# A change to a kernel

A Trainium2 kernel in raw Bass. Each change is traced through the code before it is run; then its result is given, and at the end why.

## The inputs

The reference program's inputs, by name, type and shape:

~~~text
x: float32 [6250, 96]
src: int32 [200000]
dst: int32 [200000]
edge_attr_32: float32 [200000, 32]
L0_gnn_W: float32 [96, 96]
L0_gnn_att_src: float32 [4, 24]
L0_gnn_att_dst: float32 [4, 24]
L0_gnn_gat_bias: float32 [96]
L0_gnn_proj_W: float32 [96, 96]
L0_gnn_proj_b: float32 [96]
L0_gnn_ln_g: float32 [96]
L0_gnn_ln_b: float32 [96]
L1_gnn_W1_msg: float32 [96, 96]
L1_gnn_W1_edge: float32 [32, 96]
L1_gnn_W1_root: float32 [96, 96]
L1_gnn_b1: float32 [96]
L1_gnn_W2_msg: float32 [96, 96]
L1_gnn_W2_edge: float32 [32, 96]
L1_gnn_W2_root: float32 [96, 96]
L1_gnn_b2: float32 [96]
L2_gnn_W1_l: float32 [96, 96]
L2_gnn_b1: float32 [96]
L2_gnn_W1_r: float32 [96, 96]
L2_gnn_W2_l: float32 [96, 96]
L2_gnn_b2: float32 [96]
L2_gnn_W2_r: float32 [96, 96]
L3_gnn_W1: float32 [96, 96]
L3_gnn_b1: float32 [96]
L3_gnn_W2: float32 [96, 96]
L3_gnn_b2: float32 [96]
L3_gnn_W3: float32 [96, 96]
L3_gnn_b3: float32 [96]
~~~

## The kernel

This version passes the check below. Parts that the changes do not touch are left out, as marked.

~~~python
from contextlib import ExitStack
import concourse.bass as bass
from concourse import mybir
P = 128
NODES = 6250
EDGES = 200000
DIM = 96
HEADS = 4
HDIM = DIM // HEADS
EDGE_DIM = 32
NB = -(-NODES // P)
NPAD = NB * P
LAST = NODES - (NB - 1) * P
GB = 7
NG = NB // GB
S = 8
T = -(-EDGES // (P * 2 * S)) * 2 * S
EPAD = P * T
ITERS = T // (2 * S)
HB = 16
HI = 64
HW = HDIM + 1
SW = HEADS * HW
W0 = SW + HEADS
BIG = 1e30
OUT_COLS = 256
F32 = mybir.dt.float32
I32 = mybir.dt.int32
BF16 = mybir.dt.bfloat16
ALU = mybir.AluOpType
ACT = mybir.ActivationFunctionType
AX = mybir.AxisListType
ATT, PROJ, MAX1, MAX2, MEAN1, MEAN2, GCN1, GCN2, GCN3 = range(9)
PHASE_COLS = [W0 + HEADS, DIM] + [2 * DIM] * 4 + [DIM] * 3
PASS_OF_PHASE = {ATT: 0, MAX1: 1, MAX2: 2, MEAN1: 3, MEAN2: 4, GCN1: 5, GCN2: 6, GCN3: 7}
MAX_PASSES = (1, 2)
def out_group_base(phase, kind):
    n = 0
    for f in range(9):
        if f == phase and kind == "rows":
            return n
        n += NG
        if f in PASS_OF_PHASE:
            if f == phase:
                return n
            n += NG
stage_base = out_group_base
def build(nc, x, src, dst, dst_before, edge_attr, att_W, att_src, att_dst, gat_bias, proj_WT, proj_b, ln_g, ln_b,
# ... lines 49 to 51 left out
    def sb(name, shape, dt=F32, stack=ctx):
        return stack.enter_context(nc.sbuf_tensor(name, shape, dt))
    def sem(name):
        return ctx.enter_context(nc.semaphore(name))
    table0 = nc.dram_tensor("table0", (NPAD, W0), F32, kind="Internal").ap()
    table = nc.dram_tensor("table", (NPAD, DIM), F32, kind="Internal").ap()
    hist0 = nc.dram_tensor("hist0", (EPAD, W0), F32, kind="Internal").ap()
    hist = nc.dram_tensor("hist", (EPAD, DIM), F32, kind="Internal").ap()
    ad_nodes = nc.dram_tensor("ad_nodes", (NPAD, HEADS), F32, kind="Internal").ap()
    ad_starts = nc.dram_tensor("ad_starts", (EPAD, HEADS), F32, kind="Internal").ap()
    last_row = nc.dram_tensor("last_row", (HI * P,), F32, kind="Internal").ap()
    start_row = nc.dram_tensor("start_row", (HI * P,), F32, kind="Internal").ap()
    X = sb("X", [P, NB, DIM])
    C = sb("C", [P, NB, DIM])
    TB = sb("TB", [P, NB * W0])
    TB0 = TB[:, :].rearrange("p (b w) -> p b w", w=W0)
    TBW = TB[:, 0:NB * DIM].rearrange("p (b w) -> p b w", w=DIM)
    EG = sb("EG", [P, NB * W0])
    EG0 = EG[:, :].rearrange("p (b w) -> p b w", w=W0)
    EGW = EG[:, 0:NB * DIM].rearrange("p (b w) -> p b w", w=DIM)
    ARENA = sb("ARENA", [P, T * HEADS])
    AD = ARENA[:, :].rearrange("p (t h) -> p t h", h=HEADS)
    ROWB = ARENA[:, 0:NPAD]
    R = ARENA[:, 0:NB * DIM].rearrange("p (b w) -> p b w", w=DIM)
    CQ = ARENA[:, 0:NB * W0].rearrange("p (b w) -> p b w", w=W0)
    SEL = sb("SEL", [P, NPAD])
    SRC = sb("SRC", [P, T], I32)
    same = sb("same", [P, T])
    reset = sb("reset", [P, T])
    G = sb("G", [P, 2, S * W0])
    H = sb("H", [P, 2, S * W0])
    G0 = G[:, :, :].rearrange("p s (k w) -> p s k w", w=W0)
    H0 = H[:, :, :].rearrange("p s (k w) -> p s k w", w=W0)
    GW = G[:, :, 0:S * DIM].rearrange("p s (k w) -> p s k w", w=DIM)
    HWD = H[:, :, 0:S * DIM].rearrange("p s (k w) -> p s k w", w=DIM)
    EA = sb("EA", [EDGE_DIM, 2, S, P])
    idx = sb("idx", [P, 2, S], I32)
    Zs = sb("Zs", [P, S, HEADS])
    Rm = sb("Rm", [P, S + 1, HEADS])
    EX = sb("EX", [P, 2, S, HEADS])
    U = sb("U", [P, SW])
    WR = sb("WR", [DIM, 9, 2 * DIM])
    WE = sb("WE", [EDGE_DIM, 2, DIM])
# ... lines 95 to 98 left out
    XT = sb("XT", [DIM, GB * P])
    STG = sb("STG", [P, GB * P])
# ... lines 101 to 108 left out
    whole = sb("whole", [P, 1])
# ... lines 110 to 123 left out
    rcnt = sb("rcnt", [P, NB])
    dis = sb("dis", [P, NB])
    nf = sb("nf", [P, NB])
    last_i = sb("last_i", [P, NB], I32)
    start_i = sb("start_i", [P, NB], I32)
    ADN = sb("ADN", [P, NB, HEADS])
    zself = sb("zself", [P, NB, HEADS])
    mx = sb("mx", [P, NB, HEADS])
    E3 = sb("E3", [P, 3, NB, HEADS])
    rden = sb("rden", [P, NB, HEADS])
    stat = sb("stat", [P, 2, NB])
    dst0 = sb("dst0", [P, 1], I32)
    F0 = sb("F0", [P, W0 + SW])
    QT = sb("QT", [SW, 4, P])
    Q = sb("Q", [P, W0])
    DST = C[:, :, :].rearrange("p b d -> p (b d)")[:, 0:T].bitcast(I32)
    PREV = C[:, :, :].rearrange("p b d -> p (b d)")[:, T:2 * T].bitcast(I32)
    HILO = C[:, :, :].rearrange("p b d -> p (b d)")[:, 2 * T:3 * T].bitcast(BF16)
    HIB, LOB = HILO[:, 0:T], HILO[:, T:2 * T]
    TMPI = EG[:, 0:T].bitcast(I32)
    OH = EG[:, T:T + HB * (HI + P)].bitcast(BF16)
    OHHI = OH[:, 0:2 * HB * HI].rearrange("p (s k m) -> p s k m", s=2, k=HB)
    OHLO = OH[:, 2 * HB * HI:2 * HB * (HI + P)].rearrange("p (s k m) -> p s k m", s=2, k=HB)
    psX = ctx.enter_context(nc.psum_tensor("psX", [P, 1024], F32))
    psO = ctx.enter_context(nc.psum_tensor("psO", [P, 2048], F32))
    psA = ctx.enter_context(nc.psum_tensor("psA", [P, 512], F32))
    psB = ctx.enter_context(nc.psum_tensor("psB", [P, 512], F32))
    OUTG = psO[:, 0:GB * OUT_COLS].rearrange("p (j c) -> p j c", c=OUT_COLS)
    ETERM = psO[:, :].rearrange("p (s b c) -> p s b c", s=2, b=2)
    psM = [psA, psB]
    inputs_loaded = sem("inputs_loaded")
    pads_zeroed = sem("pads_zeroed")
    consts_made = sem("consts_made")
    filled = sem("filled")
    weights_made = sem("weights_made")
    rows_ready = sem("rows_ready")
    staged = sem("staged")
    transposed = sem("transposed")
    xt_copied = sem("xt_copied")
    out_ready = sem("out_ready")
    out_used = sem("out_used")
    table_made = sem("table_made")
# ... lines 166 to 168 left out
    small_ready = sem("small_ready")
# ... lines 170 to 179 left out
    ad_scattered = sem("ad_scattered")
    ad_loaded = sem("ad_loaded")
    ad_first = sem("ad_first")
    gathered_of = [[sem(f"gathered{s}_passes{c}") for s in range(2)] for c in range(0, 8, 4)]
    idx_ready = [sem("idx_ready0"), sem("idx_ready1")]
    block_done = [sem("block_done0"), sem("block_done1")]
    hist_stored = [sem("hist_stored0"), sem("hist_stored1")]
    ea_loaded = [sem("ea_loaded0"), sem("ea_loaded1")]
# ... lines 188 to 193 left out
    end_free = sem("end_free")
    turn = {e: sem(f"turn_{e}") for e in ("pe", "act", "dve", "pool")}
# ... lines 196 to 198 left out
    N_INPUTS = 0
    block = ctx.enter_context(nc.Block())
    vec_rows = [proj_b, ln_g, ln_b, m1_b, m2_b, s1_b, s2_b, g1_b, g2_b, g3_b]
    PB, LG, LB, B_M1, B_M2, B_S1, B_S2, B_G1, B_G2, B_G3 = range(10)
# ... lines 203 to 218 left out
    ALL_LOADED = 16 * len(input_loads)
    @block.gpsimd
    def _(pool):
        nc.gpsimd.memset(ident[:, :], 0.0).then_inc(turn["pool"], 1)
        nc.gpsimd.memset(upper[:, :], 1.0).then_inc(turn["pool"], 1)
        pool.wait_ge(turn["pool"], 2)
        nc.gpsimd.affine_select(out=ident[:, :], in_=ident[:, :], compare_op=ALU.not_equal, fill=1.0, base=0,
                                pattern=[[-1, P]], channel_multiplier=1).then_inc(consts_made, 1)
        nc.gpsimd.affine_select(out=upper[:, :], in_=upper[:, :], compare_op=ALU.is_gt, fill=0.0, base=0,
                                pattern=[[1, HI]], channel_multiplier=-1).then_inc(consts_made, 1)
        nc.gpsimd.iota(iota_i[:, :], pattern=[[1, P]], base=0, channel_multiplier=0).then_inc(consts_made, 1)
        nc.gpsimd.iota(bound_i[:, :], pattern=[[0, 1]], base=T, channel_multiplier=T).then_inc(consts_made, 1)
        pool.wait_ge(node_idx, 1)
        pool.wait_ge(ad_made, 1)
        pool.wait_ge(starts_zeroed, 16)
        for b in range(NB):
            pool.indirect_dma_start(out=ad_starts, out_offset=bass.IndirectOffsetOnAxis(ap=start_i[:, b:b + 1], axis=0),
                                    in_=ADN[:, b, :], in_offset=None,
                                    bounds_check=EPAD - 1, oob_is_err=False).then_inc(ad_scattered, 16)
        pool.wait_ge(ad_stored, 16)
        pool.wait_ge(ad_loaded, 16)
        pool.indirect_dma_start(out=AD[:, 0, :], out_offset=None, in_=ad_nodes,
                                in_offset=bass.IndirectOffsetOnAxis(ap=dst0[:, 0:1], axis=0)).then_inc(ad_first, 16)
        for q in range(8):
            tab = table0 if q == 0 else table
            rec = hist0 if q == 0 else hist
            width = W0 if q == 0 else DIM
            pool.wait_ge(table_stored, 16 * NG * (q + 1))
            with pool.Fori(0, ITERS) as i:
                for s in range(2):
                    pool.wait_ge(idx_ready[s], i + (q * ITERS + 1))
                    pool.sem_inc(turn["pool"], 1)
                    pool.wait_ge(block_done[s], i + (q * ITERS + 1))
                    pool.sem_inc(turn["pool"], 1)
                    for k in range(S):
                        pool.indirect_dma_start(
                            out=G[:, s, k * width:(k + 1) * width], out_offset=None, in_=tab,
                            in_offset=bass.IndirectOffsetOnAxis(ap=idx[:, s, k:k + 1], axis=0)).then_inc(
                                gathered_of[q // 4][s], 16)
            pool.wait_ge(hist_stored[0], 32 + 16 * ITERS * (q + 1))
            pool.wait_ge(hist_stored[1], 32 + 16 * ITERS * (q + 1))
            pool.wait_ge(end_free, q + 1)
            for b in range(NB):
                pool.indirect_dma_start(
                    out=EG[:, b * width:(b + 1) * width], out_offset=None, in_=rec,
                    in_offset=bass.IndirectOffsetOnAxis(ap=last_i[:, b:b + 1], axis=0)).then_inc(end_gathered, 16)
    @block.sync
    def _(sp):
        sp.wait_ge(pads_zeroed, 1)
        for a, b in input_loads:
# ... lines 269 to 278 left out
        def store_table(q):
            tab = (table0 if q == 0 else table).rearrange("(b p) w -> p b w", p=P)
            tv = TB0 if q == 0 else TBW
            with sp.Fori(0, NG) as g:
                sp.wait_ge(table_made, g + (q * NG + 1))
                sp.dma_start(tab[:, bass.ds(g * GB, GB), :], tv[:, bass.ds(g * GB, GB), :]).then_inc(table_stored, 16)
        def edge_pass(q):
            rec = hv0 if q == 0 else hv
            width = W0 if q == 0 else DIM
            if q in MAX_PASSES:
                for s in range(2):
                    if q == MAX_PASSES[1]:
                        sp.wait_ge(eterm_ready[s], ITERS)
                    sp.dma_start(EA[:, s, :, :], ea[:, s * S:(s + 1) * S, :]).then_inc(ea_loaded[s], 16)
            def store(i, s):
                sp.wait_ge(block_done[s], i + (q * ITERS + 2))
                sp.dma_start(rec[:, bass.ds(i * (2 * S * width) + s * S * width, S * width)],
                             H[:, s, 0:S * width]).then_inc(hist_stored[s], 16)
            if q in MAX_PASSES:
                n0 = MAX_PASSES.index(q) * ITERS
                with sp.Fori(0, ITERS - 1) as i:
                    for s in range(2):
                        store(i, s)
                        sp.wait_ge(eterm_ready[s], i + (n0 + 1))
                        sp.dma_start(EA[:, s, :, :], ea[:, bass.ds(i * (2 * S) + (s * S + 2 * S), S), :]).then_inc(ea_loaded[s], 16)
                for s in range(2):
                    sp.wait_ge(block_done[s], (q + 1) * ITERS + 1)
                    sp.dma_start(rec[:, (T - 2 * S + s * S) * width:(T - 2 * S + s * S + S) * width],
                                 H[:, s, 0:S * width]).then_inc(hist_stored[s], 16)
            else:
                with sp.Fori(0, ITERS) as i:
                    for s in range(2):
                        store(i, s)
# ... lines 312 to 317 left out
        sp.wait_ge(ends_stored, 32)
        sp.dma_start(ROWB, last_row[0:NPAD].partition_broadcast(P)).then_inc(rowb_loaded, 16)
        sp.wait_ge(rowb_used, 1)
        sp.dma_start(ROWB, start_row[0:NPAD].partition_broadcast(P)).then_inc(rowb_loaded, 16)
        sp.wait_ge(rowb_used, 2)
        sp.wait_ge(ad_scattered, 16 * NB)
        sp.dma_start(ARENA[:, :], ad_starts.rearrange("(p t) h -> p (t h)", p=P)).then_inc(ad_loaded, 16)
        for q in range(8):
            if q > 0:
                store_table(q)
            edge_pass(q)
        sp.wait_ge(rows_ready, 9)
        sp.dma_start(out[0:(NB - 1) * P, :].rearrange("(b p) d -> p b d", p=P), X[:, 0:NB - 1, :]).then_inc(out_stored, 16)
        sp.dma_start(out[(NB - 1) * P:NODES, :], X[0:LAST, NB - 1, :]).then_inc(out_stored, 16)
        sp.wait_ge(out_stored, 32)
    @block.tensor
    def _(pe):
        def node_phase(f):
            cols = PHASE_COLS[f]
            base = out_group_base(f, "rows")
            with pe.Fori(0, NG) as g:
                pe.wait_ge(staged, g + (stage_base(f, "rows") + 1))
                pe.sem_inc(turn["pe"], 1)
                for j in range(GB):
                    mm = pe.transpose(psX[0:DIM, j * P:(j + 1) * P], STG[:, j * DIM:(j + 1) * DIM], ident[:, :])
                mm.then_inc(transposed, 1)
                pe.wait_ge(xt_copied, g + (f * NG + 1))
                pe.sem_inc(turn["pe"], 1)
                pe.wait_ge(out_used, g + (base + 1))
                pe.sem_inc(turn["pe"], 1)
                for j in range(GB):
                    mm = pe.matmul(OUTG[:, j, 0:cols], XT[:, j * P:(j + 1) * P], WR[:, f, 0:cols], start=True, stop=True)
                mm.then_inc(out_ready, 1)
        def edge_terms(q):
            n0 = MAX_PASSES.index(q) * ITERS
            pe.wait_ge(out_used, out_group_base({1: MAX1, 2: MAX2}[q], "carry") + 1)
            with pe.Fori(0, ITERS) as i:
                for s in range(2):
                    pe.wait_ge(ea_loaded[s], i * 16 + 16 * (n0 + 1))
                    pe.sem_inc(turn["pe"], 1)
                    pe.wait_ge(block_done[s], i + (q * ITERS + 1))
                    pe.sem_inc(turn["pe"], 1)
                    for k in range(S):
                        mm = pe.matmul(ETERM[:, s, k // 4, (k % 4) * DIM:(k % 4 + 1) * DIM], EA[:, s, k, :],
                                       WE[:, n0 // ITERS, :], start=True, stop=True)
                    mm.then_inc(eterm_ready[s], 1)
        small = [0]
        def carries(f, q):
            def wait_small():
                small[0] += 1
                pe.wait_ge(small_ready, small[0])
            wait_small()
            if q == 0:
                pe.transpose(psA[0:SW, 0:P], F0[:, 0:SW], ident[:, :])
                pe.transpose(psA[0:SW, P:2 * P], F0[:, W0:W0 + SW], ident[:, :]).then_inc(small_done, 1)
                wait_small()
                pe.transpose(psB[:, 0:SW], QT[:, 2, :], ident[0:SW, 0:SW])
                pe.transpose(psB[:, P:P + SW], QT[:, 0, :], ident[0:SW, 0:SW]).then_inc(small_done, 1)
            else:
                pe.transpose(psA[0:DIM, 0:P], HWD[:, 1, S - 1, :], ident[:, :]).then_inc(small_done, 1)
                wait_small()
                pe.transpose(psB[:, 0:DIM], QT[0:DIM, 0, :], ident[0:DIM, 0:DIM]).then_inc(small_done, 1)
            wait_small()
            width = W0 if q == 0 else DIM
            base = out_group_base(f, "carry")
            with pe.Fori(0, NG) as g:
                pe.wait_ge(out_used, g + (base + 1))
                pe.sem_inc(turn["pe"], 1)
                pe.wait_ge(staged, g + (stage_base(f, "carry") + 1))
                pe.sem_inc(turn["pe"], 1)
                for j in range(GB):
                    mm = pe.matmul(OUTG[:, j, 0:width], STG[:, j * P:(j + 1) * P], Q[:, 0:width],
                                   start=True, stop=True)
                mm.then_inc(out_ready, 1)
        pe.wait_ge(consts_made, 4)
        pe.wait_ge(weights_made, 1)
        node_phase(ATT)
        with pe.Fori(0, T // (2 * HB)) as i:
            for s in range(2):
                pe.wait_ge(onehots[s], i + 1)
                for k in range(HB):
                    mm = pe.matmul(psM[s][0:HI, 0:P], OHHI[:, s, k, :], OHLO[:, s, k, :], start=(k == 0), stop=(k == HB - 1))
                mm.then_inc(counted[s], 1)
        small[0] += 1
        pe.wait_ge(small_ready, small[0])
# ... lines 403 to 412 left out
        for b in range(NB):
            mm = pe.matmul(psB[:, b:b + 1], SEL[:, b * P:(b + 1) * P], ones[:, 0:1], start=True, stop=True)
        mm.then_inc(small_done, 1)
        carries(ATT, 0)
        node_phase(PROJ)
        for f in (MAX1, MAX2, MEAN1, MEAN2, GCN1, GCN2, GCN3):
            q = PASS_OF_PHASE[f]
            node_phase(f)
            if q in MAX_PASSES:
                edge_terms(q)
            carries(f, q)
    @block.scalar
    def _(act):
        def node_phase(f):
            rowsrc = X if f in (ATT, MAX1, MEAN1, GCN1) else C
            if f > 0:
                act.wait_ge(rows_ready, f)
            act.wait_ge(out_ready, stage_base(f, "rows")) if f > 0 else None
            act.sem_inc(turn["act"], 1)
            with act.Fori(0, NG) as g:
                nc.scalar.copy(STG[:, 0:GB * DIM].rearrange("p (j d) -> p j d", d=DIM),
                               rowsrc[:, bass.ds(g * GB, GB), :]).then_inc(staged, 1)
                act.wait_ge(transposed, g + (f * NG + 1))
                if f == PROJ:
                    nc.scalar.activation(XT[:, :], psX[0:DIM, 0:GB * P], ACT.Identity, bias=gbT[:, 0:1]).then_inc(xt_copied, 1)
                else:
                    nc.scalar.copy(XT[:, :], psX[0:DIM, 0:GB * P]).then_inc(xt_copied, 1)
        def edge_pass(q):
            with act.Fori(0, ITERS - 1) as i:
                for s in range(2):
                    if q == 0:
                        act.wait_ge(exp_in, i * 2 + (s + 1))
                        nc.scalar.activation(EX[:, :, :, :], EX[:, :, :, :], ACT.Exp).then_inc(exp_done, 1)
                    act.wait_ge(gathered_of[q // 4][s], i * (16 * S) + 16 * S * (q % 4 * ITERS + 1))
                    act.sem_inc(turn["act"], 1)
                    nc.scalar.copy(idx[:, s, :], SRC[:, bass.ds(i * (2 * S) + (2 * S + s * S), S)]).then_inc(idx_ready[s], 1)
            for s in range(2):
                if q == 0:
                    act.wait_ge(exp_in, 2 * (ITERS - 1) + s + 1)
                    nc.scalar.activation(EX[:, :, :, :], EX[:, :, :, :], ACT.Exp).then_inc(exp_done, 1)
                if q < 7:
                    act.wait_ge(gathered_of[q // 4][s], 16 * S * ITERS * (q % 4 + 1))
                    nc.scalar.copy(idx[:, s, :], SRC[:, s * S:(s + 1) * S]).then_inc(idx_ready[s], 1)
        def carries(f):
            with act.Fori(0, NG) as g:
                act.wait_ge(out_ready, g + stage_base(f, "carry"))
                act.sem_inc(turn["act"], 1)
                nc.scalar.copy(STG[:, :], SEL[:, bass.ds(g * (GB * P), GB * P)]).then_inc(staged, 1)
        exps = [2 * ITERS]
        def exp(ap):
            exps[0] += 1
            act.wait_ge(exp_in, exps[0])
            nc.scalar.activation(ap, ap, ACT.Exp).then_inc(exp_done, 1)
        roots = [0]
        def root(ap):
            roots[0] += 1
            act.wait_ge(sqrt_in, roots[0])
            nc.scalar.activation(ap, ap, ACT.Sqrt).then_inc(sqrt_done, 1)
# ... lines 471 to 482 left out
        root(stat[:, 1, :])
        for f in (MAX1, MAX2, MEAN1, MEAN2, GCN1, GCN2, GCN3):
            node_phase(f)
            edge_pass(PASS_OF_PHASE[f])
            carries(f)
            if f in (MAX2, MEAN2, GCN3):
                root(stat[:, 1, :])
    @block.vector
    def _(dve):
        steps = [0, 0]
        def link(ins):
            steps[0] += 1
            ins.then_inc(dve_step, 1)
            dve.wait_ge(dve_step, steps[1] + steps[0])
        def per(v, n, w):
            return v.unsqueeze(2).broadcast_to([P, n, w])
        def row(j, n):
            return rows[:, j:j + 1, :].broadcast_to([P, n, DIM])
        tt = nc.vector.tensor_tensor
        ts = nc.vector.tensor_scalar
        stt = nc.vector.scalar_tensor_tensor
        nc.vector.memset(X[96:P, NB - 1, :], 0.0).then_inc(pads_zeroed, 1)
        link(nc.vector.memset(H[:, :, :], 0.0))
        nc.vector.memset(zero64[:, :], 0.0).then_inc(filled, 1)
        link(nc.vector.memset(ones[:, :], 1.0))
        link(nc.vector.memset(onesrow[:, :], 0.0))
        link(nc.vector.memset(onesrow[:, HDIM:SW:HW], 1.0))
        link(nc.vector.memset(Rm[:, :, :], 0.0))
        link(nc.vector.memset(deg[:, :], 0.0))
        nc.vector.memset(SEL[:, :], 0.0).then_inc(zero_ready, 1)
        dve.wait_ge(consts_made, 4)
        link(nc.vector.tensor_copy(iota_b[:, :], iota_i[:, :]))
        link(nc.vector.tensor_copy(bound[:, 0:1], bound_i[:, :]))
        link(ts(bound[:, 1:2], bound[:, 0:1], float(T), None, ALU.add))
        dve.wait_ge(inputs_loaded, ALL_LOADED)
        link(nc.vector.memset(WR[:, ATT, HDIM:SW:HW], 0.0))
        for j, a in enumerate((0, 1)):
# ... lines 520 to 525 left out
        dve.sem_inc(out_used, 1)
        dve.sem_inc(block_done[0], 1)
        dve.sem_inc(block_done[1], 1)
        link(nc.vector.tensor_copy(dst0[:, :], DST[:, 0:1]))
        link(tt(same[:, :], DST, PREV, ALU.is_equal))
        link(nc.vector.tensor_reduce(whole[:, :], same[:, :], AX.X, ALU.min))
        link(ts(wdiag[:, :], ident[:, :], whole[:, 0:1], None, ALU.mult))
        link(nc.vector.memset(same[:, 0:1], 0.0))
        link(ts(reset[:, :], same[:, :], -1.0, BIG, ALU.add, ALU.mult))
        link(ts(TMPI, DST, 7, None, ALU.logical_shift_right))
        link(nc.vector.tensor_copy(HIB, TMPI))
# ... lines 537 to 568 left out
        base = steps[0]
# ... lines 570 to 582 left out
        steps[0] = base + 4 * (T // (2 * HB))
        steps[1] = 0
        link(nc.vector.tensor_tensor_scan(out=ends[:, :], data0=zero64[:, :], data1=deg[:, :], initial=0.0,
                                          op0=ALU.add, op1=ALU.add))
# ... lines 587 to 627 left out
        small = [4, 4]
        def small_sent():
            small[0] += 1
            dve.sem_inc(small_ready, 1)
        def small_got():
            small[1] += 1
            dve.wait_ge(small_done, small[1])
# ... lines 635 to 638 left out
        def prev_state(view, s, k, w):
            return view[:, s, k - 1, 0:w] if k else view[:, 1 - s, S - 1, 0:w]
        def attention_pass():
            base = steps[0]
            with dve.Fori(0, ITERS) as i:
                for s in range(2):
                    here = bass.ds(i * (2 * S) + s * S, S)
                    steps[1] = i * (2 * ATT_LINKS)
                    dve.wait_ge(gathered_of[0][s], i * (16 * S) + 16 * S)
                    dve.sem_inc(turn["dve"], 1)
                    link(tt(Zs[:, :, :], G0[:, s, :, SW:W0], AD[:, here, :], ALU.add))
                    link(stt(Zs[:, :, :], Zs[:, :, :], 0.2, Zs[:, :, :], ALU.mult, ALU.max))
# ... lines 651 to 673 left out
        ATT_LINKS = 2 + HEADS + 3 + 2 + 1 + 2 * S
        def running_pass(q):
            base = steps[0]
            biggest = q in MAX_PASSES
            mask, op0, op1 = (reset, ALU.add, ALU.max) if biggest else (same, ALU.mult, ALU.add)
            links = S + (2 if biggest else 0)
            with dve.Fori(0, ITERS) as i:
                for s in range(2):
                    steps[1] = i * (2 * links)
                    dve.wait_ge(gathered_of[q // 4][s], i * (16 * S) + 16 * S * (q % 4 * ITERS + 1))
                    dve.sem_inc(turn["dve"], 1)
                    if biggest:
                        dve.wait_ge(eterm_ready[s], i + (MAX_PASSES.index(q) * ITERS + 1))
                        for h in range(2):
                            ks = slice(4 * h, 4 * h + 4)
                            link(tt(GW[:, s, ks, :], GW[:, s, ks, :],
                                    ETERM[:, s, h, 0:4 * DIM].rearrange("p (k w) -> p k w", w=DIM), ALU.add))
                    dve.wait_ge(hist_stored[s], i * 16 + 16 * (q * ITERS + 2))
                    dve.sem_inc(turn["dve"], 1)
                    for k in range(S):
                        link(stt(HWD[:, s, k, :], prev_state(HWD, s, k, DIM), mask[:, bass.ds(i * (2 * S) + (s * S + k), 1)],
                                 GW[:, s, k, :], op0, op1))
                    dve.sem_inc(block_done[s], 1)
                assert steps[0] - base == 2 * links
            steps[0] = base + 2 * links * ITERS
            steps[1] = 0
# ... lines 700 to 753 left out
            steps[1] = 0
            if q in MAX_PASSES:
                link(tt(EGW, EGW, per(valid[:, :], NB, DIM), ALU.mult))
        def layernorm(V, tmp):
            link(nc.vector.reduce_sum(stat[:, 0, :], V, AX.X))
            link(ts(stat[:, 0, :], stat[:, 0, :], 1.0 / DIM, None, ALU.mult))
            link(tt(V, V, per(stat[:, 0, :], NB, DIM), ALU.subtract))
            link(tt(tmp, V, V, ALU.mult))
            link(nc.vector.reduce_sum(stat[:, 1, :], tmp, AX.X))
            link(ts(stat[:, 1, :], stat[:, 1, :], 1.0 / DIM, 1e-5, ALU.mult, ALU.add))
            roots[0] += 1
            dve.sem_inc(sqrt_in, 1)
            dve.wait_ge(sqrt_done, roots[0])
            link(nc.vector.reciprocal(stat[:, 1, :], stat[:, 1, :]))
            link(tt(V, V, per(stat[:, 1, :], NB, DIM), ALU.mult))
        def next_x():
            link(tt(X[:, :, :], X[:, :, :], EGW, ALU.add))
            layernorm(X[:, :, :], EGW)
            dve.sem_inc(rows_ready, 1)
# ... lines 773 to 803 left out
        for f in (MAX1, MAX2, MEAN1, MEAN2, GCN1, GCN2, GCN3):
            q = PASS_OF_PHASE[f]
            node_rows(f)
            dve.sem_inc(end_free, 1)
            running_pass(q)
            carries(f, q)
            if f in (MAX1, MAX2):
                link(tt(EGW, EGW, R, ALU.add))
                act_out = C[:, :, :] if f == MAX1 else EGW
                link(stt(act_out, EGW, 0.01, EGW, ALU.mult, ALU.max))
            elif f in (MEAN1, MEAN2):
                link(tt(EGW, EGW, per(rcnt[:, :], NB, DIM), ALU.mult))
                link(tt(EGW, EGW, R, ALU.add))
                if f == MEAN1:
                    link(ts(C[:, :, :], EGW, 0.0, None, ALU.max))
            else:
                link(tt(EGW, EGW, TBW, ALU.add))
                link(tt(EGW, EGW, per(dis[:, :], NB, DIM), ALU.mult))
                link(tt(EGW, EGW, row({GCN1: B_G1, GCN2: B_G2, GCN3: B_G3}[f], NB), ALU.add))
                if f != GCN3:
                    link(ts(C[:, :, :], EGW, 0.0, None, ALU.max))
            if f in (MAX2, MEAN2, GCN3):
                next_x()
            else:
                dve.sem_inc(rows_ready, 1)
    ctx.close()
_INS = ["x", "src", "dst", "dst_before", "edge_attr", "L0_gnn_W", "L0_gnn_att_src", "L0_gnn_att_dst",
# ... lines 831 to 835 left out
def kernel(**inputs):
# ... lines 837 to 854 left out
    for name in _INS:
        a = _np.ascontiguousarray(laid[name])
        arrays[f"in_{name}"] = a
        args.append(nc.dram_tensor(f"in_{name}", a.shape, _mybir.dt.from_np(a.dtype), kind="ExternalInput").ap())
    args.append(nc.dram_tensor("out_0", (NODES, DIM), F32, kind="ExternalOutput").ap())
# ... lines 860 to 863 left out
~~~

## The check

Each version is built for the chip and then run in the instruction-level simulator with its race detector on. The run must end, and the outputs must be finite and agree with the reference within bounds. A version can fail by a data race, a semaphore race, a deadlock, NaN or inf, wrong values, a read of memory that it has not written, or a refusal by the build. The simulator fills memory that was never written with NaN and refuses most reads of bytes that still belong to an earlier tile. The race detector takes semaphore waits and drains, with what follows from them, as order. Queue order serves between TensorE's matmuls and transposes, except in the row-tile case below; on another engine it does not order a compute instruction's write after an earlier compute instruction's read, whatever the distance. It also counts as data races, when nothing orders them, two engines on one PSUM bank and 32-partition quadrant, reads included; two matmuls from different row tiles of one tiling mode into one bank and quadrant; and two Pool instructions in which different Q7 cores both read or both write the same 16 partitions, the cores being counted from each operand's start partition. A wait on an engine's compute instruction covers its earlier compute instructions. Most reads of SBUF or PSUM bytes last written under another tensor's name are refused, padding included.

## Change 1, to the kernel above

~~~diff
--- before.py
+++ after.py
@@ -24,6 +24,13 @@
 W0 = SW + HEADS
 BIG = 1e30
 OUT_COLS = 256
+CB = NB + 1
+ROW = 64 * P
+KC = 7
+NK = NB // KC
+CS = 4
+COUNT_PASSES = (1, 2)
+assert 2 * CS * ITERS * len(COUNT_PASSES) == T
 F32 = mybir.dt.float32
 I32 = mybir.dt.int32
 BF16 = mybir.dt.bfloat16
@@ -33,6 +40,7 @@
 ATT, PROJ, MAX1, MAX2, MEAN1, MEAN2, GCN1, GCN2, GCN3 = range(9)
 PHASE_COLS = [W0 + HEADS, DIM] + [2 * DIM] * 4 + [DIM] * 3
 PASS_OF_PHASE = {ATT: 0, MAX1: 1, MAX2: 2, MEAN1: 3, MEAN2: 4, GCN1: 5, GCN2: 6, GCN3: 7}
+GATHER_PASSES = 3
 MAX_PASSES = (1, 2)
 def out_group_base(phase, kind):
     n = 0
@@ -57,6 +65,7 @@
     table = nc.dram_tensor("table", (NPAD, DIM), F32, kind="Internal").ap()
     hist0 = nc.dram_tensor("hist0", (EPAD, W0), F32, kind="Internal").ap()
     hist = nc.dram_tensor("hist", (EPAD, DIM), F32, kind="Internal").ap()
+    counts = nc.dram_tensor("counts", (CB * P, ROW), F32, kind="Internal").ap()
     ad_nodes = nc.dram_tensor("ad_nodes", (NPAD, HEADS), F32, kind="Internal").ap()
     ad_starts = nc.dram_tensor("ad_starts", (EPAD, HEADS), F32, kind="Internal").ap()
     last_row = nc.dram_tensor("last_row", (HI * P,), F32, kind="Internal").ap()
@@ -68,6 +77,7 @@
     TBW = TB[:, 0:NB * DIM].rearrange("p (b w) -> p b w", w=DIM)
     EG = sb("EG", [P, NB * W0])
     EG0 = EG[:, :].rearrange("p (b w) -> p b w", w=W0)
+    EGD = EG[:, 0:CB * DIM].rearrange("p (b w) -> p b w", w=DIM)
     EGW = EG[:, 0:NB * DIM].rearrange("p (b w) -> p b w", w=DIM)
     ARENA = sb("ARENA", [P, T * HEADS])
     AD = ARENA[:, :].rearrange("p (t h) -> p t h", h=HEADS)
@@ -75,16 +85,23 @@
     R = ARENA[:, 0:NB * DIM].rearrange("p (b w) -> p b w", w=DIM)
     CQ = ARENA[:, 0:NB * W0].rearrange("p (b w) -> p b w", w=W0)
     SEL = sb("SEL", [P, NPAD])
-    SRC = sb("SRC", [P, T], I32)
-    same = sb("same", [P, T])
-    reset = sb("reset", [P, T])
+    EDG = sb("EDG", [P, 4, T])
+    SRC, CELL = EDG[:, 0, :].bitcast(I32), EDG[:, 3, :].bitcast(I32)
+    same, reset = EDG[:, 1, :], EDG[:, 2, :]
+    CNT = EDG[:, :, :].rearrange("p a t -> p (a t)").rearrange("p (c k m) -> p c k m", c=NK, k=KC)
     G = sb("G", [P, 2, S * W0])
     H = sb("H", [P, 2, S * W0])
     G0 = G[:, :, :].rearrange("p s (k w) -> p s k w", w=W0)
     H0 = H[:, :, :].rearrange("p s (k w) -> p s k w", w=W0)
     GW = G[:, :, 0:S * DIM].rearrange("p s (k w) -> p s k w", w=DIM)
     HWD = H[:, :, 0:S * DIM].rearrange("p s (k w) -> p s k w", w=DIM)
-    EA = sb("EA", [EDGE_DIM, 2, S, P])
+    EAZ = sb("EAZ", [P, 2 * S * P])
+    EA = EAZ[0:EDGE_DIM, :].rearrange("p (s k m) -> p s k m", s=2, k=S)
+    cidx = sb("cidx", [P, 2, CS], I32)
+    count_one = sb("count_one", [P, 2])
+    lead = sb("lead", [P, 1])
+    chunk_f = sb("chunk_f", [P, 1])
+    chunk_i = sb("chunk_i", [P, 1], I32)
     idx = sb("idx", [P, 2, S], I32)
     Zs = sb("Zs", [P, S, HEADS])
     Rm = sb("Rm", [P, S + 1, HEADS])
@@ -127,15 +144,17 @@
     last_i = sb("last_i", [P, NB], I32)
     start_i = sb("start_i", [P, NB], I32)
     ADN = sb("ADN", [P, NB, HEADS])
-    zself = sb("zself", [P, NB, HEADS])
-    mx = sb("mx", [P, NB, HEADS])
-    E3 = sb("E3", [P, 3, NB, HEADS])
-    rden = sb("rden", [P, NB, HEADS])
+    small_G = G[:, :, :].rearrange("p s w -> p (s w)")[:, 0:6 * NB * HEADS].rearrange("p (a b h) -> p a b h", a=6, h=HEADS)
+    E3, zself, mx, rden = small_G[:, 0:3], small_G[:, 3], small_G[:, 4], small_G[:, 5]
     stat = sb("stat", [P, 2, NB])
     dst0 = sb("dst0", [P, 1], I32)
     F0 = sb("F0", [P, W0 + SW])
     QT = sb("QT", [SW, 4, P])
     Q = sb("Q", [P, W0])
+    LEADS = ARENA[:, 0:T]
+    COLF = ARENA[:, T:2 * T]
+    COLI = ARENA[:, 2 * T:3 * T].bitcast(I32)
+    NODE_IOTA = ARENA[:, 0:NPAD].bitcast(I32)
     DST = C[:, :, :].rearrange("p b d -> p (b d)")[:, 0:T].bitcast(I32)
     PREV = C[:, :, :].rearrange("p b d -> p (b d)")[:, T:2 * T].bitcast(I32)
     HILO = C[:, :, :].rearrange("p b d -> p (b d)")[:, 2 * T:3 * T].bitcast(BF16)
@@ -180,7 +199,16 @@
     ad_scattered = sem("ad_scattered")
     ad_loaded = sem("ad_loaded")
     ad_first = sem("ad_first")
-    gathered_of = [[sem(f"gathered{s}_passes{c}") for s in range(2)] for c in range(0, 8, 4)]
+    gathered = [sem("gathered0"), sem("gathered1")]
+    counts_zeroed = sem("counts_zeroed")
+    counted_edges = sem("counted_edges")
+    cells_ready = [sem("cells_ready0"), sem("cells_ready1")]
+    piece_loaded = [sem(f"piece_loaded{c}") for c in range(NK)]
+    pieces_used = sem("pieces_used")
+    sums_ready = [sem("sums_ready0"), sem("sums_ready1")]
+    sums_used = [sem("sums_used0"), sem("sums_used1")]
+    iota_wanted = sem("iota_wanted")
+    iota_made = sem("iota_made")
     idx_ready = [sem("idx_ready0"), sem("idx_ready1")]
     block_done = [sem("block_done0"), sem("block_done1")]
     hist_stored = [sem("hist_stored0"), sem("hist_stored1")]
@@ -228,6 +256,7 @@
                                 pattern=[[1, HI]], channel_multiplier=-1).then_inc(consts_made, 1)
         nc.gpsimd.iota(iota_i[:, :], pattern=[[1, P]], base=0, channel_multiplier=0).then_inc(consts_made, 1)
         nc.gpsimd.iota(bound_i[:, :], pattern=[[0, 1]], base=T, channel_multiplier=T).then_inc(consts_made, 1)
+        nc.gpsimd.iota(chunk_i[:, :], pattern=[[0, 1]], base=0, channel_multiplier=1).then_inc(consts_made, 1)
         pool.wait_ge(node_idx, 1)
         pool.wait_ge(ad_made, 1)
         pool.wait_ge(starts_zeroed, 16)
@@ -239,13 +268,26 @@
         pool.wait_ge(ad_loaded, 16)
         pool.indirect_dma_start(out=AD[:, 0, :], out_offset=None, in_=ad_nodes,
                                 in_offset=bass.IndirectOffsetOnAxis(ap=dst0[:, 0:1], axis=0)).then_inc(ad_first, 16)
-        for q in range(8):
+        count_cells = counts.rearrange("r (c o) -> (r c) o", o=1)
+        def count_edges(column, cells):
+            pool.indirect_dma_start(out=count_cells, out_offset=bass.IndirectOffsetOnAxis(ap=cells, axis=0),
+                                    in_=count_one[:, column:column + 1], in_offset=None,
+                                    compute_op=ALU.add).then_inc(counted_edges, 16)
+        for q in range(GATHER_PASSES):
             tab = table0 if q == 0 else table
             rec = hist0 if q == 0 else hist
             width = W0 if q == 0 else DIM
             pool.wait_ge(table_stored, 16 * NG * (q + 1))
+            if q == COUNT_PASSES[0]:
+                pool.wait_ge(counts_zeroed, 16 * 2 * CB)
+                pool.wait_ge(cells_ready[0], 1)
+                count_edges(0, cidx[:, 0, 0:1])
             with pool.Fori(0, ITERS) as i:
                 for s in range(2):
+                    if q in COUNT_PASSES:
+                        n0 = COUNT_PASSES.index(q) * ITERS
+                        pool.wait_ge(cells_ready[s], i + (n0 + 1))
+                        pool.sem_inc(turn["pool"], 1)
                     pool.wait_ge(idx_ready[s], i + (q * ITERS + 1))
                     pool.sem_inc(turn["pool"], 1)
                     pool.wait_ge(block_done[s], i + (q * ITERS + 1))
@@ -254,7 +296,11 @@
                         pool.indirect_dma_start(
                             out=G[:, s, k * width:(k + 1) * width], out_offset=None, in_=tab,
                             in_offset=bass.IndirectOffsetOnAxis(ap=idx[:, s, k:k + 1], axis=0)).then_inc(
-                                gathered_of[q // 4][s], 16)
+                                gathered[s], 16)
+                        if q in COUNT_PASSES and k % 2 == 1:
+                            pool.wait_ge(counted_edges, i * (16 * 2 * CS) + 16 * (n0 * 2 * CS + s * CS + k // 2 + 1))
+                            pool.sem_inc(turn["pool"], 1)
+                            count_edges(1, cidx[:, s, k // 2:k // 2 + 1])
             pool.wait_ge(hist_stored[0], 32 + 16 * ITERS * (q + 1))
             pool.wait_ge(hist_stored[1], 32 + 16 * ITERS * (q + 1))
             pool.wait_ge(end_free, q + 1)
@@ -262,6 +308,8 @@
                 pool.indirect_dma_start(
                     out=EG[:, b * width:(b + 1) * width], out_offset=None, in_=rec,
                     in_offset=bass.IndirectOffsetOnAxis(ap=last_i[:, b:b + 1], axis=0)).then_inc(end_gathered, 16)
+        pool.wait_ge(iota_wanted, 1)
+        nc.gpsimd.iota(NODE_IOTA, pattern=[[1, NPAD]], base=0, channel_multiplier=0).then_inc(iota_made, 1)
     @block.sync
     def _(sp):
         sp.wait_ge(pads_zeroed, 1)
@@ -286,6 +334,7 @@
             rec = hv0 if q == 0 else hv
             width = W0 if q == 0 else DIM
             if q in MAX_PASSES:
+                sp.wait_ge(counts_zeroed, 16 * 2 * CB)
                 for s in range(2):
                     if q == MAX_PASSES[1]:
                         sp.wait_ge(eterm_ready[s], ITERS)
@@ -322,10 +371,20 @@
         sp.wait_ge(rowb_used, 2)
         sp.wait_ge(ad_scattered, 16 * NB)
         sp.dma_start(ARENA[:, :], ad_starts.rearrange("(p t) h -> p (t h)", p=P)).then_inc(ad_loaded, 16)
-        for q in range(8):
+        for q in range(GATHER_PASSES):
             if q > 0:
                 store_table(q)
             edge_pass(q)
+        sp.wait_ge(counted_edges, 16 * (T + 1))
+        sp.wait_ge(rows_ready, MEAN1)
+        blocks = counts.rearrange("(b p) c -> b p c", p=P)
+        for n in range(8 - GATHER_PASSES):
+            with sp.Fori(0, CB) as b:
+                for c in range(NK):
+                    sp.wait_ge(pieces_used, b * NK + (n * CB * NK + c + 1))
+                    sp.dma_start(CNT[:, c, :, :].rearrange("p k m -> p (k m)"),
+                                 blocks[bass.ds(b, 1), :, c * KC * P:(c + 1) * KC * P].rearrange("a p c -> (a p) c")
+                                 ).then_inc(piece_loaded[c], 16)
         sp.wait_ge(rows_ready, 9)
         sp.dma_start(out[0:(NB - 1) * P, :].rearrange("(b p) d -> p b d", p=P), X[:, 0:NB - 1, :]).then_inc(out_stored, 16)
         sp.dma_start(out[(NB - 1) * P:NODES, :], X[0:LAST, NB - 1, :]).then_inc(out_stored, 16)
@@ -361,6 +420,35 @@
                         mm = pe.matmul(ETERM[:, s, k // 4, (k % 4) * DIM:(k % 4 + 1) * DIM], EA[:, s, k, :],
                                        WE[:, n0 // ITERS, :], start=True, stop=True)
                     mm.then_inc(eterm_ready[s], 1)
+        def sum_by_counts(n):
+            pe.wait_ge(table_made, (n + GATHER_PASSES + 1) * NG)
+            with pe.Fori(0, CB // 2) as i:
+                for half in range(2):
+                    pe.wait_ge(sums_used[half], i + (n * CB // 2 + 1))
+                    pe.sem_inc(turn["pe"], 1)
+                    for c in range(NK):
+                        pe.wait_ge(piece_loaded[c], i * 32 + 16 * (n * CB + half + 1))
+                        for k in range(KC):
+                            b = c * KC + k
+                            mm = pe.matmul(psM[half][:, 0:DIM], CNT[:, c, k, :], TBW[:, b, :],
+                                           start=(b == 0), stop=(b == NB - 1))
+                        if c < NK - 1:
+                            mm.then_inc(pieces_used, 1)
+                    mm.then_inc(sums_ready[half], 1)
+                    pe.wait_ge(sums_ready[half], i + (n * CB // 2 + 1))
+                    pe.sem_inc(pieces_used, 1)
+        def spread_leads(f):
+            small[0] += 1
+            pe.wait_ge(small_ready, small[0])
+            base = out_group_base(f, "carry")
+            with pe.Fori(0, NG) as g:
+                pe.wait_ge(out_used, g + (base + 1))
+                pe.sem_inc(turn["pe"], 1)
+                pe.wait_ge(staged, g + (stage_base(f, "carry") + 1))
+                pe.sem_inc(turn["pe"], 1)
+                for j in range(GB):
+                    mm = pe.matmul(OUTG[:, j, 0:DIM], STG[:, j * P:(j + 1) * P], EGD[:, 0, :], start=True, stop=True)
+                mm.then_inc(out_ready, 1)
         small = [0]
         def carries(f, q):
             def wait_small():
@@ -389,7 +477,7 @@
                     mm = pe.matmul(OUTG[:, j, 0:width], STG[:, j * P:(j + 1) * P], Q[:, 0:width],
                                    start=True, stop=True)
                 mm.then_inc(out_ready, 1)
-        pe.wait_ge(consts_made, 4)
+        pe.wait_ge(consts_made, 5)
         pe.wait_ge(weights_made, 1)
         node_phase(ATT)
         with pe.Fori(0, T // (2 * HB)) as i:
@@ -420,9 +508,13 @@
             node_phase(f)
             if q in MAX_PASSES:
                 edge_terms(q)
-            carries(f, q)
+                carries(f, q)
+            else:
+                sum_by_counts(q - GATHER_PASSES)
+                spread_leads(f)
     @block.scalar
     def _(act):
+        small_of_leads = 4 + 3 * GATHER_PASSES + 1
         def node_phase(f):
             rowsrc = X if f in (ATT, MAX1, MEAN1, GCN1) else C
             if f > 0:
@@ -437,22 +529,43 @@
                     nc.scalar.activation(XT[:, :], psX[0:DIM, 0:GB * P], ACT.Identity, bias=gbT[:, 0:1]).then_inc(xt_copied, 1)
                 else:
                     nc.scalar.copy(XT[:, :], psX[0:DIM, 0:GB * P]).then_inc(xt_copied, 1)
+        def zero_counts(rows64):
+            act.dma_start(counts[rows64, 0:NB * P].rearrange("p (a c) -> p a c", a=NK),
+                          EAZ[0:64, 0:KC * P].unsqueeze(1).broadcast_to([64, NK, KC * P])).then_inc(counts_zeroed, 16)
+        def cell_columns(first, s):
+            nc.scalar.copy(cidx[:, s, :], CELL[:, first]).then_inc(cells_ready[s], 1)
         def edge_pass(q):
+            if q == COUNT_PASSES[0]:
+                for s in range(2):
+                    cell_columns(slice(s * CS, (s + 1) * CS), s)
             with act.Fori(0, ITERS - 1) as i:
+                if q == 0:
+                    zero_counts(bass.ds(i * 64, 64))
                 for s in range(2):
                     if q == 0:
                         act.wait_ge(exp_in, i * 2 + (s + 1))
                         nc.scalar.activation(EX[:, :, :, :], EX[:, :, :, :], ACT.Exp).then_inc(exp_done, 1)
-                    act.wait_ge(gathered_of[q // 4][s], i * (16 * S) + 16 * S * (q % 4 * ITERS + 1))
+                    act.wait_ge(gathered[s], i * (16 * S) + 16 * S * (q * ITERS + 1))
                     act.sem_inc(turn["act"], 1)
                     nc.scalar.copy(idx[:, s, :], SRC[:, bass.ds(i * (2 * S) + (2 * S + s * S), S)]).then_inc(idx_ready[s], 1)
+                    if q in COUNT_PASSES:
+                        n0 = COUNT_PASSES.index(q) * ITERS
+                        act.wait_ge(counted_edges, i * (16 * 2 * CS) + 16 * (n0 * 2 * CS + (s + 1) * CS + 1))
+                        act.sem_inc(turn["act"], 1)
+                        cell_columns(bass.ds(i * (2 * CS) + ((n0 + 1) * 2 * CS + s * CS), CS), s)
+            if q == 0:
+                for r in range(ITERS - 1, 2 * CB):
+                    zero_counts(slice(r * 64, (r + 1) * 64))
             for s in range(2):
                 if q == 0:
                     act.wait_ge(exp_in, 2 * (ITERS - 1) + s + 1)
                     nc.scalar.activation(EX[:, :, :, :], EX[:, :, :, :], ACT.Exp).then_inc(exp_done, 1)
-                if q < 7:
-                    act.wait_ge(gathered_of[q // 4][s], 16 * S * ITERS * (q % 4 + 1))
+                if q < GATHER_PASSES - 1:
+                    act.wait_ge(gathered[s], 16 * S * ITERS * (q + 1))
                     nc.scalar.copy(idx[:, s, :], SRC[:, s * S:(s + 1) * S]).then_inc(idx_ready[s], 1)
+                if q == COUNT_PASSES[0]:
+                    act.wait_ge(counted_edges, 16 * ((ITERS - 1) * 2 * CS + (s + 1) * CS + 1))
+                    cell_columns(slice(ITERS * 2 * CS + s * CS, ITERS * 2 * CS + (s + 1) * CS), s)
         def carries(f):
             with act.Fori(0, NG) as g:
                 act.wait_ge(out_ready, g + stage_base(f, "carry"))
@@ -483,7 +596,10 @@
         root(stat[:, 1, :])
         for f in (MAX1, MAX2, MEAN1, MEAN2, GCN1, GCN2, GCN3):
             node_phase(f)
-            edge_pass(PASS_OF_PHASE[f])
+            if PASS_OF_PHASE[f] < GATHER_PASSES:
+                edge_pass(PASS_OF_PHASE[f])
+            elif f == MEAN1:
+                act.wait_ge(small_ready, small_of_leads)
             carries(f)
             if f in (MAX2, MEAN2, GCN3):
                 root(stat[:, 1, :])
@@ -504,15 +620,20 @@
         nc.vector.memset(X[96:P, NB - 1, :], 0.0).then_inc(pads_zeroed, 1)
         link(nc.vector.memset(H[:, :, :], 0.0))
         nc.vector.memset(zero64[:, :], 0.0).then_inc(filled, 1)
+        link(nc.vector.memset(EAZ[:, :], 0.0))
+        link(nc.vector.memset(count_one[:, 0:1], 0.0))
+        link(nc.vector.memset(count_one[:, 1:2], 1.0))
         link(nc.vector.memset(ones[:, :], 1.0))
         link(nc.vector.memset(onesrow[:, :], 0.0))
         link(nc.vector.memset(onesrow[:, HDIM:SW:HW], 1.0))
         link(nc.vector.memset(Rm[:, :, :], 0.0))
         link(nc.vector.memset(deg[:, :], 0.0))
         nc.vector.memset(SEL[:, :], 0.0).then_inc(zero_ready, 1)
-        dve.wait_ge(consts_made, 4)
+        dve.wait_ge(consts_made, 5)
         link(nc.vector.tensor_copy(iota_b[:, :], iota_i[:, :]))
         link(nc.vector.tensor_copy(bound[:, 0:1], bound_i[:, :]))
+        link(nc.vector.tensor_copy(chunk_f[:, :], chunk_i[:, :]))
+        link(ts(chunk_f[:, :], chunk_f[:, :], -float(P), None, ALU.add))
         link(ts(bound[:, 1:2], bound[:, 0:1], float(T), None, ALU.add))
         dve.wait_ge(inputs_loaded, ALL_LOADED)
         link(nc.vector.memset(WR[:, ATT, HDIM:SW:HW], 0.0))
@@ -526,10 +647,29 @@
         dve.sem_inc(out_used, 1)
         dve.sem_inc(block_done[0], 1)
         dve.sem_inc(block_done[1], 1)
+        dve.sem_inc(pieces_used, NK)
+        dve.sem_inc(sums_used[0], 1)
+        dve.sem_inc(sums_used[1], 1)
         link(nc.vector.tensor_copy(dst0[:, :], DST[:, 0:1]))
         link(tt(same[:, :], DST, PREV, ALU.is_equal))
         link(nc.vector.tensor_reduce(whole[:, :], same[:, :], AX.X, ALU.min))
         link(ts(wdiag[:, :], ident[:, :], whole[:, 0:1], None, ALU.mult))
+        link(nc.vector.tensor_tensor_scan(out=LEADS, data0=same[:, :], data1=same[:, :], initial=1.0,
+                                          op0=ALU.mult, op1=ALU.mult))
+        link(nc.vector.tensor_copy(lead[:, :], DST[:, 0:1]))
+        link(stt(lead[:, :], lead[:, :], 1.0, same[:, 0:1], ALU.add, ALU.mult))
+        link(ts(lead[:, :], lead[:, :], -1.0, None, ALU.add))
+        link(ts(COLF, DST, -1.0, chunk_f[:, 0:1], ALU.mult, ALU.add))
+        link(tt(COLF, COLF, LEADS, ALU.mult))
+        link(tt(COLF, COLF, DST, ALU.add))
+        link(ts(COLI, COLF, float(P), None, ALU.add))
+        link(ts(CELL, COLI, 7, 20, ALU.logical_shift_right, ALU.logical_shift_left))
+        link(ts(COLI, COLI, P - 1, None, ALU.bitwise_and))
+        link(tt(CELL, CELL, COLI, ALU.bitwise_or))
+        link(ts(COLI, SRC, P - 1, 13, ALU.bitwise_and, ALU.logical_shift_left))
+        link(tt(CELL, CELL, COLI, ALU.bitwise_or))
+        link(ts(COLI, SRC, (HI - 1) * P, None, ALU.bitwise_and))
+        link(tt(CELL, CELL, COLI, ALU.bitwise_or))
         link(nc.vector.memset(same[:, 0:1], 0.0))
         link(ts(reset[:, :], same[:, :], -1.0, BIG, ALU.add, ALU.mult))
         link(ts(TMPI, DST, 7, None, ALU.logical_shift_right))
@@ -644,7 +784,7 @@
                 for s in range(2):
                     here = bass.ds(i * (2 * S) + s * S, S)
                     steps[1] = i * (2 * ATT_LINKS)
-                    dve.wait_ge(gathered_of[0][s], i * (16 * S) + 16 * S)
+                    dve.wait_ge(gathered[s], i * (16 * S) + 16 * S)
                     dve.sem_inc(turn["dve"], 1)
                     link(tt(Zs[:, :, :], G0[:, s, :, SW:W0], AD[:, here, :], ALU.add))
                     link(stt(Zs[:, :, :], Zs[:, :, :], 0.2, Zs[:, :, :], ALU.mult, ALU.max))
@@ -680,7 +820,7 @@
             with dve.Fori(0, ITERS) as i:
                 for s in range(2):
                     steps[1] = i * (2 * links)
-                    dve.wait_ge(gathered_of[q // 4][s], i * (16 * S) + 16 * S * (q % 4 * ITERS + 1))
+                    dve.wait_ge(gathered[s], i * (16 * S) + 16 * S * (q * ITERS + 1))
                     dve.sem_inc(turn["dve"], 1)
                     if biggest:
                         dve.wait_ge(eterm_ready[s], i + (MAX_PASSES.index(q) * ITERS + 1))
@@ -754,6 +894,25 @@
             steps[1] = 0
             if q in MAX_PASSES:
                 link(tt(EGW, EGW, per(valid[:, :], NB, DIM), ALU.mult))
+        def sum_by_counts(f, n):
+            with dve.Fori(0, CB // 2) as i:
+                for half in range(2):
+                    dve.wait_ge(sums_ready[half], i + (n * CB // 2 + 1))
+                    ts(EGD[:, bass.ds(i * 2 + half, 1), :], psM[half][:, 0:DIM].unsqueeze(1), 1.0, None,
+                       ALU.mult).then_inc(sums_used[half], 1)
+            for half in range(2):
+                dve.wait_ge(sums_used[half], (n + 1) * CB // 2 + 1)
+            dve.sem_inc(small_ready, 1)
+            base = out_group_base(f, "carry")
+            start = steps[0]
+            with dve.Fori(0, NG) as g:
+                steps[1] = g
+                dve.wait_ge(out_ready, g + (base + 1))
+                dve.sem_inc(turn["dve"], 1)
+                link(tt(EGD[:, bass.ds(g * GB + 1, GB), :], EGD[:, bass.ds(g * GB + 1, GB), :], OUTG[:, :, 0:DIM], ALU.add))
+                dve.sem_inc(out_used, 1)
+            steps[0] = start + NG
+            steps[1] = 0
         def layernorm(V, tmp):
             link(nc.vector.reduce_sum(stat[:, 0, :], V, AX.X))
             link(ts(stat[:, 0, :], stat[:, 0, :], 1.0 / DIM, None, ALU.mult))
@@ -766,7 +925,7 @@
             dve.wait_ge(sqrt_done, roots[0])
             link(nc.vector.reciprocal(stat[:, 1, :], stat[:, 1, :]))
             link(tt(V, V, per(stat[:, 1, :], NB, DIM), ALU.mult))
-        def next_x():
+        def next_x(EGW=EGW):
             link(tt(X[:, :, :], X[:, :, :], EGW, ALU.add))
             layernorm(X[:, :, :], EGW)
             dve.sem_inc(rows_ready, 1)
@@ -804,26 +963,34 @@
         for f in (MAX1, MAX2, MEAN1, MEAN2, GCN1, GCN2, GCN3):
             q = PASS_OF_PHASE[f]
             node_rows(f)
-            dve.sem_inc(end_free, 1)
-            running_pass(q)
-            carries(f, q)
+            EG_F = EGW if q < GATHER_PASSES else EGD[:, 1:CB, :]
+            if q < GATHER_PASSES:
+                dve.sem_inc(end_free, 1)
+                running_pass(q)
+                carries(f, q)
+            else:
+                sum_by_counts(f, q - GATHER_PASSES)
             if f in (MAX1, MAX2):
-                link(tt(EGW, EGW, R, ALU.add))
-                act_out = C[:, :, :] if f == MAX1 else EGW
-                link(stt(act_out, EGW, 0.01, EGW, ALU.mult, ALU.max))
+                link(tt(EG_F, EG_F, R, ALU.add))
+                act_out = C[:, :, :] if f == MAX1 else EG_F
+                link(stt(act_out, EG_F, 0.01, EG_F, ALU.mult, ALU.max))
             elif f in (MEAN1, MEAN2):
-                link(tt(EGW, EGW, per(rcnt[:, :], NB, DIM), ALU.mult))
-                link(tt(EGW, EGW, R, ALU.add))
+                link(tt(EG_F, EG_F, per(rcnt[:, :], NB, DIM), ALU.mult))
+                link(tt(EG_F, EG_F, R, ALU.add))
                 if f == MEAN1:
-                    link(ts(C[:, :, :], EGW, 0.0, None, ALU.max))
+                    link(ts(C[:, :, :], EG_F, 0.0, None, ALU.max))
             else:
-                link(tt(EGW, EGW, TBW, ALU.add))
-                link(tt(EGW, EGW, per(dis[:, :], NB, DIM), ALU.mult))
-                link(tt(EGW, EGW, row({GCN1: B_G1, GCN2: B_G2, GCN3: B_G3}[f], NB), ALU.add))
+                link(tt(EG_F, EG_F, TBW, ALU.add))
+                link(tt(EG_F, EG_F, per(dis[:, :], NB, DIM), ALU.mult))
+                link(tt(EG_F, EG_F, row({GCN1: B_G1, GCN2: B_G2, GCN3: B_G3}[f], NB), ALU.add))
                 if f != GCN3:
-                    link(ts(C[:, :, :], EGW, 0.0, None, ALU.max))
+                    link(ts(C[:, :, :], EG_F, 0.0, None, ALU.max))
+            if f == MAX2:
+                dve.sem_inc(iota_wanted, 1)
+                dve.wait_ge(iota_made, 1)
+                link(ts(SEL[:, :], NODE_IOTA, lead[:, 0:1], None, ALU.is_equal))
             if f in (MAX2, MEAN2, GCN3):
-                next_x()
+                next_x(EG_F)
             else:
                 dve.sem_inc(rows_ready, 1)
     ctx.close()
~~~

### Trace

1. Hunks in order.
 - Constants: CB=50, ROW=8192, KC=NK=7, CS=4, GATHER_PASSES=3; 2·4·98·2=1568=T.
 - DRAM `counts` (6400×8192). View EGD; tensors EDG (with views SRC, same, reset, CELL, and CNT over all four) and EAZ; small tensors cidx, count_one, lead, chunk_f, chunk_i.
 - E3/zself/mx/rden move into G; LEADS/COLF/COLI/NODE_IOTA views of ARENA.
 - Semaphores: one `gathered` pair, plus counts_zeroed, counted_edges, cells_ready, piece_loaded, pieces_used, sums_ready, sums_used, iota_wanted, iota_made.
 - Pool: chunk_i iota, accumulating scatters in passes 1 and 2, final iota.
 - SP: three passes, then pieces of `counts` into CNT.
 - PE: sum_by_counts into psA/psB, spread_leads into OUTG.
 - ACT: zero_counts DMAs, cell_columns copies, a small_ready wait.
 - DVE: CELL arithmetic, sum_by_counts, SEL rewrite, EG_F.

2. Sizes. CNT takes 7·7·128=6272=4·1568 words, exactly EDG. EGD takes 50·96=4800 of EG's 5096. small_G takes 6·196=1176 of G's 1664. SBUF grows by 6272−4704 bytes plus about 52, some 1.6 KB; the full total cannot be formed because tensors are left out.

3. Is `counts` zeroed before use? The loop issues i=0..96 and the tail r=97..99: 100 DMAs of 64 rows, 1600 increments, which is `16 * 2 * CB`. Columns 0..6271 are written, and SP reads only 7·896=6272. EAZ is zeroed by a linked memset before weights_made, which PE awaits before `transposed`, which ACT awaits. SP's EA load waits `counts_zeroed`, so the source stays zero. Closed.

4. Scatter ordering. The seed DMA brings counted_edges to 16. At q=1, i=0, s=0, k=1 the wait is 16; at s=1 it is 16·5=80, after five DMAs. At q=2 n0=98 and the first wait is 16·785, after 1+784 DMAs. The end is 16·1569, which SP awaits. Every accumulate follows the preceding one's completion.

5. Cell double buffering. cells_ready[s] receives 1+97+1 in pass 1 and 97 in pass 2, 196 in all; Pool's last wait is 97+98+1=196. ACT rewrites cidx[:, s] only after `16 * (n0 * 2 * CS + (s + 1) * CS + 1)`, when that half's four scatters are done. The last columns are (96+99)·8=1560..1567. No cycle: Pool's wait inside a block needs only its own DMA.

6. Are indices unique within one DMA? An edge on the leading run of chunk p goes to row p through LEADS; any other edge has a destination that begins in that chunk. Two partitions therefore never name one cell. The padding edges' values come from left-out kernel lines, so nothing is claimed for them.

7. Cell encoding. `ts(CELL, COLI, 7, 20, ...)` gives block·2^20, then OR of (src&127)·2^13, src&8064 and COLI&127. This matches block·128·8192 + row·8192 + column. COLI reaches at most 6399 for a node below NPAD, so the block reaches 49 and CELL nearly 52,000,000. On VectorE the shifts and ORs are raw-bit operations, exact on 32 bits as the Trainium skill states on its DVE scalar-operand page. CELL is right in EDG.

8. Does CELL survive its move to the index buffer? The move is `nc.scalar.copy(cidx[:, s, :], CELL[:, first])`, int32 to int32 on ScalarE. The Trainium skill's ScalarE page gives that engine's compute as FP32 internal; a plain copy runs through it. An fp32 significand holds 24 bits. Cells from 2^24 = 16·2^20 need 25 bits or more, and from 2^25 26 bits.
 - Blocks 0..15 are exact: cell 3·2^20+5 stays.
 - Block 20 (nodes 2432..2559): 20·2^20+5 is odd above 2^24 and rounds to 20·2^20+4, so destination 5 is counted as 4.
 - Block 40: values step by 4, so dst&127=5 becomes 4, 6 becomes 8 and 7 becomes 8.
 The older `nc.scalar.copy(idx...)` moves SRC values below 6272, which this limit never touches. No other instruction writes cidx.

9. Consequence. Destinations in count blocks 16..31 keep only even columns, and blocks 32..49 only multiples of 4. Odd nodes from about 1920 upward lose their incoming sums and neighbours receive them. Rounding from 127 can carry into the next source block's column field. Distinct cells can also collapse into one: two partitions in one DMA may then name one cell and lose an addend. All data stay finite. sum_by_counts uses this matrix in MEAN1 through GCN3, so every output depends on it.

10. Remaining semaphores. pieces_used starts at 7; per block PE adds six on matmuls and one after its `sums_ready` wait. SP at b=1, c=0 waits 8, which is piece 0 released. piece_loaded at n, b waits 16·(50n+b+1), one DMA per block. sums_used starts at 1 and DVE adds 25 per phase; its final wait is 25(n+1)+1. These agree.

11. CNT over SRC/same/reset/CELL: SP waits counted_edges in full and `rows_ready, MEAN1` (4), given after MAX2's next_x. DVE's mask reads precede through its linked steps and `rows_ready`, ACT's copies through gathered and counted_edges.

12. PSUM. psA and psB are one bank each; PE refills a half only after DVE's sums_used. ACT touches psX there. spread_leads keeps seven out_ready and out_used per carry. small_ready reaches 4+9+1=14, as small_of_leads states; carries is partly left out.

13. SEL and ARENA. Pool's iota waits iota_wanted, sent after the linked read of R; DVE waits iota_made before the compare with `lead`. ACT next reads SEL after small_ready 14. EGD[:, 0] is rewritten only after all out_ready of the prior phase. In order. The use of small_G in attention code is partly left out and is not judged.

14. Weighing: no unordered access or stuck wait appears in the printed lines. The one fault met is the fp32 passage of 26-bit cell numbers through ScalarE, on every schedule, because it depends on values alone. The doubt left is whether an equal-dtype int32 copy is carried out bit for bit. The forecast is finite but wrong aggregates from MEAN1 onward.

Verdict before the run: it gives wrong values (chance of passing: 35 in 100).

### Result

The version passed the check.

## Why change 1 passed

A near version failed with a data race:

~~~text
RaceCondition: Single-core race (core 0)
WRITE(EAZ) without proper synchronization with prior op READ(EAZ) that updates counts_zeroed to 1600, but this WRITE only waited on counts_zeroed >= 0. Both are SDMA packets (numbered per (queue, engine) ring, over the whole run, in the order their producers registered them): prior is packets on HWDGE queue of Activation (qActDynamicHW) engines 0,1,2,3,4,5,6,7,8,9,10,11,12,13,14,15 (#99 on engine 0); current is packets on HWDGE queue of SP (qSPDynamicHW) engines 0,1,2,3,4,5,6,7,8,9,10,11,12,13,14,15 (#254 on engine 0): different DMA queues, and nothing but a waited semaphore orders packets acr [cut]
[cut]
~~~

From that version to this one:

~~~diff
--- before.py
+++ after.py
@@ -335,4 +335,5 @@
             width = W0 if q == 0 else DIM
             if q in MAX_PASSES:
+                sp.wait_ge(counts_zeroed, 16 * 2 * CB)
                 for s in range(2):
                     if q == MAX_PASSES[1]:
~~~

The place that could most easily have broken is `EAZ`, which has two users. `zero_counts` reads `EAZ[0:64, 0:KC * P]` as a zero source in 100 DMAs on the Activation queue; later SP loads edge attributes into `EA`, a view of `EAZ[0:EDGE_DIM, :]`. Compute that follows ACT's issue of those DMAs says nothing of their completion: the Trainium skill's DMA page makes the full completion semaphore the only order, and the message says the same of different queues.

In the near version SP issued the first `EA` load with no wait on `counts_zeroed`. The message names READ(EAZ) bringing it to 1600 and an SP write that had waited for 0. The added `sp.wait_ge(counts_zeroed, 16 * 2 * CB)` waits for 16·2·50=1600, so all 100 reads are complete first. The rule comes from message and skill page alike. Pool's own wait on 1600 guards `counts` on another engine and does not hold SP.

The cell numbers, up to about 52,400,000, passed through `nc.scalar.copy(cidx[:, s, :], CELL[:, first])` and the outputs agreed, so the simulator likely keeps an equal-dtype int32 copy exact. Whether the chip does was not run.

The trace in hindsight. Step 8 went wrong. It took "FP32 internal" for ScalarE to mean that `nc.scalar.copy(cidx[:, s, :], CELL[:, first])`, int32 to int32, rounds at 24 bits. The page states no rule for an integer copy on ScalarE; the 2^24 limit is stated for VectorE. Step 14 recorded this doubt and still forecast wrong values. Steps 9 and 14 fall with it as forecasts for the simulator, and "on every schedule" claimed more than the evidence gave. The suspicion stays in tension with the page's FP32 wording, and the pass does not settle it for the chip.

No printed line states the copy's precision, so the code could only have shown that the point was open; it gave no ground for certainty. Step 7's "nearly 52,000,000" is a little low: block 49 with src&127 at 127 reaches 49·2^20 + 127·2^13 = 52,420,608 before the column is added. That is still 26 bits, so nothing turns on it.

Step 3 did visit the real risk and closed it with the right line; the counts in steps 2, 4, 5 and 10 recount correctly.

To carry over. When a buffer that a DMA on one queue reads gets a second use as a DMA destination on another, look for a wait by the second issuer on the first's full completion count. Treat an engine's "FP32 internal" as an open doubt about an equal-dtype integer copy, not as proof that it rounds.
